# A change to a kernel

A Trainium2 kernel in Tile for eight cores. Each change is traced through the code before it is run; then its result is given, and at the end why.

## The inputs

From the reference program:

~~~python
kernel_name = 'mk_seq_postln_d1_jaxref_r4_fa5f1f'
~~~

The reference program's inputs, by name, type and shape, before any split over the cores:

~~~text
L0_attn_x: bfloat16 [8, 1024, 256]
L0_attn_Wq: bfloat16 [256, 256]
L0_attn_bq: bfloat16 [256]
L0_attn_Wdown: bfloat16 [256, 64]
L0_attn_bdown: bfloat16 [64]
L0_attn_Wup: bfloat16 [64, 512]
L0_attn_bup: bfloat16 [512]
L0_attn_Wout: bfloat16 [256, 256]
L0_attn_bout: bfloat16 [256]
L0_ffn_w_router: bfloat16 [256]
L0_ffn_W1: bfloat16 [256, 1024]
L0_ffn_b1: bfloat16 [1024]
L0_ffn_W2: bfloat16 [1024, 256]
L0_ffn_b2: bfloat16 [256]
~~~

## The kernel

This version passes the check below. Lines that stand in the diff are not repeated here, as marked.

~~~python
import numpy as np
import concourse.bass as bass
import concourse.tile as tile
from concourse import mybir
from concourse.replica_groups import get_cc_xor_peer_info
F32 = mybir.dt.float32
BF16 = mybir.dt.bfloat16
ALU = mybir.AluOpType
ACTF = mybir.ActivationFunctionType
AX = mybir.AxisListType
ENG = mybir.EngineType
NB = 8
# ... lines 13 to 159 stand in the diff
        sig = keep.tile([128, NB], F32, name="sig")
        wsel = keep.tile([128, NB], F32, name="wsel")
        srow = keep.tile([1, NB, 128], F32, name="srow")
# ... lines 163 to 332 stand in the diff
                if rank == 0:
                    for b in group:
                        nc.sync.dma_start(out=out[b, 0:128, :], in_=zout[:, b, :])
                    total = 0
                    for r in range(1, 8):
                        total += bin(get_cc_xor_peer_info(arm.logical + r, r).peer_dma_mask).count("1")
                    for b in group:
                        cc.wait_inc(cc.sems[8 + b], total, acquire=[land[b][:]])
                        nc.sync.dma_start(out=out[b, 128:1024, :].rearrange("(r p) d -> p r d", p=128),
                                          in_=land[b][:, 1:8, :])
                else:
                    info = get_cc_xor_peer_info(arm.logical, rank)
                    for b in group:
# ... lines 346 to 354 stand in the diff
~~~

## The check

Each version is built for the chip and then run in the instruction-level simulator with its race detector on. The run must end, and the outputs must be finite and agree with the reference within bounds. A version can fail by a data race, a semaphore race, a deadlock, NaN or inf, wrong values, a read of memory that it has not written, or a refusal by the build. The simulator fills memory that was never written with NaN and refuses most reads of bytes that still belong to an earlier tile. Tile gives a tile its slot at its first write; tiles of one tag take their slots in the order in which the code first writes them, while other ready work may be reordered; a deadlock over slots is found when the kernel is built.

## Change 1, to the kernel above

~~~diff
--- before.py
+++ after.py
@@ -13,147 +13,22 @@
 D = 256
 H = 16
 F = 1024
-GROUPS = ((0, 1, 2, 3), (4, 5, 6, 7))
+GROUPS = ((0, 1, 2, 3), (4, 5), (6, 7))
 def input_shard_spec():
     return {"L0_attn_x": (None, ("core_a", "core_b", "hbm"), None)}
 def kernel(tc, ins, outs):
     nc = tc.nc
     x = ins["L0_attn_x"]
     out = outs[0]
-    pid = nc.gpsimd.partition_id()
     from contextlib import ExitStack
     with ExitStack() as es:
+        es.enter_context(tc.manual_schedule(engines={ENG.PE, ENG.Activation, ENG.DVE, ENG.Pool, ENG.SP}))
         const = es.enter_context(tc.tile_pool(name="const", bufs=1))
-        work = es.enter_context(tc.tile_pool(name="work", bufs=2))
+        work = es.enter_context(tc.tile_pool(name="work", bufs=3))
         keep = es.enter_context(tc.tile_pool(name="keep", bufs=1))
         small = es.enter_context(tc.tile_pool(name="small", bufs=4))
         ps = es.enter_context(tc.tile_pool(name="ps", bufs=1, space=bass.MemoryType.PSUM))
         x_sb = keep.tile([128, NB, D], BF16, name="x_sb")
-        nc.sync.dma_start(out=x_sb[:, 0:1, :], in_=x[0:1, :, :].rearrange("b t d -> t b d"))
-        wdown = const.tile([128, 2, 64], BF16, name="wdown")
-        nc.sync.dma_start(out=wdown[:], in_=ins["L0_attn_Wdown"][:, :].rearrange("(k p) c -> p k c", p=128))
-        wup = const.tile([64, 512], BF16, name="wup")
-        nc.sync.dma_start(out=wup[:], in_=ins["L0_attn_Wup"][:, :])
-        wq = const.tile([128, 2, D], BF16, name="wq")
-        nc.sync.dma_start(out=wq[:], in_=ins["L0_attn_Wq"][:, :].rearrange("(k p) c -> p k c", p=128))
-        wout = const.tile([128, 2, D], BF16, name="wout")
-        for k in range(2):
-            for d in range(8):
-                nc.scalar.dma_start(
-                    out=wout[16 * d:16 * d + 16, k, :],
-                    in_=ins["L0_attn_Wout"][:, :].rearrange("(h d) n -> d h n", d=16)[8 * k + d],
-                )
-        nc.sync.dma_start(out=x_sb[:, 1:8, :], in_=x[1:8, :, :].rearrange("b t d -> t b d"))
-        rows = const.tile([1, 6, 512], BF16, name="rows")
-        nc.sync.dma_start(out=rows[0:1, 0, 0:D], in_=ins["L0_attn_bq"][:].unsqueeze(0))
-        nc.sync.dma_start(out=rows[0:1, 1, :], in_=ins["L0_attn_bup"][:].unsqueeze(0))
-        nc.sync.dma_start(out=rows[0:1, 2, 0:D], in_=ins["L0_attn_bout"][:].unsqueeze(0))
-        nc.sync.dma_start(out=rows[0:1, 3, 0:D], in_=ins["L0_ffn_b2"][:].unsqueeze(0))
-        bdown = const.tile([64, 1], BF16, name="bdown")
-        nc.sync.dma_start(out=bdown[:], in_=ins["L0_attn_bdown"][:].unsqueeze(1))
-        wr_b = const.tile([128, D], BF16, name="wr_b")
-        nc.sync.dma_start(out=wr_b[:], in_=ins["L0_ffn_w_router"][:].unsqueeze(0).to_broadcast([128, D]))
-        wr_c = const.tile([128, 2], BF16, name="wr_c")
-        nc.sync.dma_start(out=wr_c[:], in_=ins["L0_ffn_w_router"][:].rearrange("(k p) -> p k", p=128),
-                          allow_slow_non_contiguous=True)
-        w1 = const.tile([128, 2, F], BF16, name="w1")
-        nc.sync.dma_start(out=w1[:], in_=ins["L0_ffn_W1"][:, :].rearrange("(k p) c -> p k c", p=128))
-        w2 = const.tile([128, 8, D], BF16, name="w2")
-        nc.sync.dma_start(out=w2[:], in_=ins["L0_ffn_W2"][:, :].rearrange("(k p) c -> p k c", p=128))
-        b1c = const.tile([128, 8], BF16, name="b1c")
-        nc.sync.dma_start(out=b1c[:], in_=ins["L0_ffn_b1"][:].rearrange("(k p) -> p k", p=128),
-                          allow_slow_non_contiguous=True)
-        ident = const.tile([128, 128], BF16, name="ident")
-        nc.gpsimd.memset(ident[:], 0.0)
-        nc.gpsimd.affine_select(out=ident[:], in_=ident[:], pattern=[[-1, 128]], compare_op=ALU.not_equal,
-                                fill=1.0, base=0, channel_multiplier=1)
-        identf = const.tile([128, 128], F32, name="identf")
-        nc.gpsimd.tensor_copy(out=identf[:], in_=ident[:])
-        jst = const.tile([128, 32], BF16, name="jst")
-        with nc.allow_low_precision("0/1 sums"):
-            nc.vector.tensor_reduce(out=jst[:], in_=ident[:].rearrange("p (i m) -> p m i", i=4), axis=AX.X, op=ALU.add)
-        e0 = const.tile([128, 128], BF16, name="e0")
-        nc.gpsimd.memset(e0[:], 0.0)
-        nc.gpsimd.memset(e0[0:1, :], 1.0)
-        mhalf = const.tile([128, 1], F32, name="mhalf")
-        nc.gpsimd.memset(mhalf[:], -0.5)
-        tall = const.tile([128, 1920], BF16, name="tall")
-        nc.gpsimd.memset(tall[:], 0.0)
-        nc.gpsimd.affine_select(out=tall[:], in_=tall[:], pattern=[[1, 1920]], compare_op=ALU.is_ge,
-                                fill=-1e-30, base=-896, channel_multiplier=-1)
-        tie = const.tile([128, 1024], BF16, name="tie")
-        nc.gpsimd.tensor_copy(out=tie[:], in_=tall[:, bass.ds(896 - pid * 128, 1024)])
-        sw = const.tile([128, 1], F32, name="sw")
-        nc.vector.tensor_reduce(out=sw[:], in_=wr_b[:], axis=AX.X, op=ALU.add)
-        wall = const.tile([128, 2, 4, 192], BF16, name="wall")
-        for k in range(2):
-            nc.vector.tensor_copy(
-                out=wall[:, k, :, 0:64].rearrange("p q (h d) -> p q h d", d=4),
-                in_=wq[:, k, :].rearrange("p (h q d) -> p q h d", q=4, d=4))
-        wdt_ps = ps.tile([128, 2, 128], BF16, name="wdt_ps", tag="t")
-        for k in range(2):
-            nc.tensor.transpose(wdt_ps[0:64, k, :], wdown[:, k, :], ident[:])
-        wdt = const.tile([64, 2, 128], BF16, name="wdt")
-        nc.vector.tensor_copy(out=wdt[:], in_=wdt_ps[0:64, :, :])
-        bias_all = const.tile([128, 4, 192], BF16, name="bias_all")
-        nc.gpsimd.memset(bias_all[:], 0.0)
-        for k in range(2):
-            cps = ps.tile([128, 512], F32, name="cps", tag="h", bufs=2)
-            nc.tensor.matmul(cps[:], wdt[:, k, :], wup[:], start=True, stop=True)
-            src = cps[:].rearrange("p (g two d) -> p g two d", two=2, d=16)
-            for q in range(4):
-                nc.vector.tensor_copy(
-                    out=wall[:, k, q, 64:128].rearrange("p (g d) -> p g d", d=4),
-                    in_=src[:, :, 0, 4 * q:4 * q + 4])
-                nc.vector.tensor_copy(
-                    out=wall[:, k, q, 128:192].rearrange("p (g d) -> p g d", d=16),
-                    in_=src[:, 4 * q:4 * q + 4, 1, :])
-        bps = ps.tile([128, 512], F32, name="bps", tag="h", bufs=2)
-        nc.tensor.matmul(bps[0:1, :], bdown[:], wup[:], start=True, stop=True)
-        brow = const.tile([1, 512], F32, name="brow")
-        nc.vector.tensor_tensor(out=brow[:], in0=bps[0:1, :], in1=rows[0:1, 1, :], op=ALU.add)
-        bsrc = brow[:].rearrange("p (g two d) -> p g two d", two=2, d=16)
-        nc.vector.tensor_copy(out=bias_all[0:1, :, 0:64].rearrange("p q (h d) -> p q h d", d=4),
-                              in_=rows[0:1, 0, 0:D].rearrange("p (h q d) -> p q h d", q=4, d=4))
-        for q in range(4):
-            nc.vector.tensor_copy(out=bias_all[0:1, q, 64:128].rearrange("p (g d) -> p g d", d=4),
-                                  in_=bsrc[:, :, 0, 4 * q:4 * q + 4])
-            nc.vector.tensor_copy(out=bias_all[0:1, q, 128:192].rearrange("p (g d) -> p g d", d=16),
-                                  in_=bsrc[:, 4 * q:4 * q + 4, 1, :])
-        wox = const.tile([128, 2, 260], BF16, name="wox")
-        acc = const.tile([128, 2, 2], F32, name="acc")
-        lo = const.tile([128, 2, 2], F32, name="lo")
-        junk = const.tile([128, D], F32, name="junk")
-        for k in range(2):
-            nc.vector.tensor_copy(out=wox[:, k, 0:256], in_=wout[:, k, :])
-            nc.vector.scalar_tensor_tensor(out=junk[:], in0=wout[:, k, :], scalar=1.0, in1=wr_b[:],
-                                           op0=ALU.mult, op1=ALU.mult, accum_out=acc[:, k, 0:1])
-            nc.vector.tensor_reduce(out=acc[:, k, 1:2], in_=wout[:, k, :], axis=AX.X, op=ALU.add)
-        nc.vector.tensor_copy(out=wox[:, :, 256:258], in_=acc[:])
-        nc.vector.tensor_tensor(out=lo[:], in0=acc[:], in1=wox[:, :, 256:258], op=ALU.subtract)
-        nc.vector.tensor_copy(out=wox[:, :, 258:260], in_=lo[:])
-        xw = const.tile([128, 2, 260], BF16, name="xw")
-        nc.gpsimd.memset(xw[:], 0.0)
-        for k in range(2):
-            nc.gpsimd.tensor_copy(out=xw[:, k, 128 * k:128 * k + 128], in_=ident[:])
-            nc.gpsimd.tensor_copy(out=xw[:, k, 256:257], in_=wr_c[:, k:k + 1])
-            nc.gpsimd.memset(xw[:, k, 257:258], 1.0)
-        boutx = const.tile([128, 260], BF16, name="boutx")
-        nc.gpsimd.memset(boutx[:], 0.0)
-        bacc = const.tile([1, 2], F32, name="bacc")
-        blo = const.tile([1, 2], F32, name="blo")
-        nc.vector.tensor_copy(out=boutx[0:1, 0:256], in_=rows[0:1, 2, 0:D])
-        nc.vector.scalar_tensor_tensor(out=junk[0:1, :], in0=rows[0:1, 2, 0:D], scalar=1.0, in1=wr_b[0:1, :],
-                                       op0=ALU.mult, op1=ALU.mult, accum_out=bacc[:, 0:1])
-        nc.vector.tensor_reduce(out=bacc[:, 1:2], in_=rows[0:1, 2, 0:D], axis=AX.X, op=ALU.add)
-        nc.vector.tensor_copy(out=boutx[0:1, 256:258], in_=bacc[:])
-        nc.vector.tensor_tensor(out=blo[:], in0=bacc[:], in1=boutx[0:1, 256:258], op=ALU.subtract)
-        nc.vector.tensor_copy(out=boutx[0:1, 258:260], in_=blo[:])
-        b2x = const.tile([128, D], BF16, name="b2x")
-        nc.gpsimd.memset(b2x[:], 0.0)
-        nc.gpsimd.tensor_copy(out=b2x[0:1, :], in_=rows[0:1, 3, 0:D])
-        b1f = const.tile([128, 8], F32, name="b1f")
-        nc.gpsimd.tensor_copy(out=b1f[:], in_=b1c[:])
         x1 = keep.tile([128, NB, D], BF16, name="x1")
         x1t = keep.tile([128, 2, NB * 128], BF16, name="x1t")
         score = keep.tile([128, NB], F32, name="score")
@@ -163,170 +38,343 @@
         sgat = [keep.tile([1, 8, 128], F32, name=f"sgat{b}") for b in range(NB)]
         zout = keep.tile([128, NB, D], BF16, name="zout")
         land = [keep.tile([128, 8, D], BF16, name=f"land{b}") for b in range(NB)]
+        wdown = const.tile([128, 2, 64], BF16, name="wdown")
+        wup = const.tile([64, 512], BF16, name="wup")
+        wq = const.tile([128, 2, D], BF16, name="wq")
+        wout = const.tile([128, 2, D], BF16, name="wout")
+        rows = const.tile([1, 6, 512], BF16, name="rows")
+        bdown = const.tile([64, 1], BF16, name="bdown")
+        wr_b = const.tile([128, D], BF16, name="wr_b")
+        wr_c = const.tile([128, 2], BF16, name="wr_c")
+        w1 = const.tile([128, 2, F], BF16, name="w1")
+        w2 = const.tile([128, 8, D], BF16, name="w2")
+        b1c = const.tile([128, 8], BF16, name="b1c")
+        nc.sync.dma_start(out=wdown[:], in_=ins["L0_attn_Wdown"][:, :].rearrange("(k p) c -> p k c", p=128))
+        nc.scalar.dma_start(out=wup[:], in_=ins["L0_attn_Wup"][:, :])
+        nc.sync.dma_start(out=x_sb[:, 0:1, :], in_=x[0:1, :, :].rearrange("b t d -> t b d"))
+        nc.scalar.dma_start(out=wq[:], in_=ins["L0_attn_Wq"][:, :].rearrange("(k p) c -> p k c", p=128))
+        nc.sync.dma_start(out=bdown[:], in_=ins["L0_attn_bdown"][:].unsqueeze(1))
+        nc.sync.dma_start(out=rows[0:1, 1, :], in_=ins["L0_attn_bup"][:].unsqueeze(0))
+        nc.scalar.dma_start(out=rows[0:1, 0, 0:D], in_=ins["L0_attn_bq"][:].unsqueeze(0))
+        nc.sync.dma_start(out=x_sb[:, 1:8, :], in_=x[1:8, :, :].rearrange("b t d -> t b d"))
+        nc.sync.dma_start(out=wout[:], in_=ins["L0_attn_Wout"][:, :].rearrange("(k p) c -> p k c", p=128))
+        nc.sync.dma_start(out=wr_b[:], in_=ins["L0_ffn_w_router"][:].unsqueeze(0).to_broadcast([128, D]))
+        nc.sync.dma_start(out=rows[0:1, 2, 0:D], in_=ins["L0_attn_bout"][:].unsqueeze(0))
+        nc.sync.dma_start(out=wr_c[:], in_=ins["L0_ffn_w_router"][:].rearrange("(k p) -> p k", p=128),
+                          allow_slow_non_contiguous=True)
+        nc.sync.dma_start(out=w1[:], in_=ins["L0_ffn_W1"][:, :].rearrange("(k p) c -> p k c", p=128))
+        nc.sync.dma_start(out=b1c[:], in_=ins["L0_ffn_b1"][:].rearrange("(k p) -> p k", p=128),
+                          allow_slow_non_contiguous=True)
+        nc.sync.dma_start(out=w2[:], in_=ins["L0_ffn_W2"][:, :].rearrange("(k p) c -> p k c", p=128))
+        nc.sync.dma_start(out=rows[0:1, 3, 0:D], in_=ins["L0_ffn_b2"][:].unsqueeze(0))
+        ident = const.tile([128, 128], BF16, name="ident")
+        nc.gpsimd.memset(ident[:], 0.0)
+        nc.gpsimd.affine_select(out=ident[:], in_=ident[:], pattern=[[-1, 128]], compare_op=ALU.not_equal,
+                                fill=1.0, base=0, channel_multiplier=1)
+        e0 = const.tile([128, 128], BF16, name="e0")
+        nc.gpsimd.memset(e0[:], 0.0)
+        nc.gpsimd.memset(e0[0:1, :], 1.0)
+        bias_all = const.tile([128, 4, 192], BF16, name="bias_all")
+        nc.gpsimd.memset(bias_all[:], 0.0)
+        identf = const.tile([128, 128], F32, name="identf")
+        jst = const.tile([128, 32], BF16, name="jst")
+        tall = const.tile([128, 1920], BF16, name="tall")
+        tie = const.tile([128, 1024], BF16, name="tie")
+        sw = const.tile([128, 1], F32, name="sw")
+        wall = const.tile([128, 2, 4, 192], BF16, name="wall")
+        wdt = const.tile([64, 2, 128], BF16, name="wdt")
+        wox = const.tile([128, 2, 258], BF16, name="wox")
+        wlo = const.tile([128, 2, 2], BF16, name="wlo")
+        acc = const.tile([128, 2, 2], F32, name="acc")
+        junk = const.tile([128, D], F32, name="junk")
+        xw = const.tile([128, 2, 258], BF16, name="xw")
+        boutx = const.tile([128, 258], BF16, name="boutx")
+        boutlo = const.tile([128, 2], BF16, name="boutlo")
+        bacc = const.tile([1, 2], F32, name="bacc")
+        b2x = const.tile([128, D], BF16, name="b2x")
+        b1f = const.tile([128, 8], F32, name="b1f")
+        with nc.allow_low_precision("0/1 sums"):
+            nc.vector.tensor_reduce(out=jst[:], in_=ident[:].rearrange("p (i m) -> p m i", i=4), axis=AX.X, op=ALU.add)
+        tbank = ps.tile([128, 4, 2, 128], BF16, name="tbank", tag="t")
+        turn = [0]
+        def tps():
+            turn[0] += 1
+            return tbank[:, turn[0] % 4]
+        wdt_ps = tps()
+        for k in range(2):
+            nc.tensor.transpose(wdt_ps[0:64, k, :], wdown[:, k, :], ident[:])
+        nc.vector.tensor_copy(out=wdt[:], in_=wdt_ps[0:64, :, :])
+        bps = ps.tile([128, 512], F32, name="bps", tag="y")
+        for k in range(2):
+            cps = ps.tile([128, 512], F32, name="cps", tag="h", bufs=2)
+            nc.tensor.matmul(cps[:], wdt[:, k, :], wup[:], start=True, stop=True)
+            src = cps[:].rearrange("p (g two d) -> p g two d", two=2, d=16)
+            nc.vector.tensor_copy(
+                out=wall[:, k, :, 64:128].rearrange("p q (g d) -> p q g d", d=4),
+                in_=src[:, :, 0, :].rearrange("p g (q d) -> p q g d", d=4))
+            nc.scalar.copy(
+                out=wall[:, k, :, 128:192].rearrange("p q (g d) -> p q g d", d=16),
+                in_=src[:, :, 1, :].rearrange("p (q g) d -> p q g d", g=4))
+            nc.vector.tensor_copy(
+                out=wall[:, k, :, 0:64].rearrange("p q (h d) -> p q h d", d=4),
+                in_=wq[:, k, :].rearrange("p (h q d) -> p q h d", q=4, d=4))
+        nc.tensor.matmul(bps[0:1, :], bdown[:], wup[:], start=True, stop=False)
+        nc.tensor.matmul(bps[0:1, :], e0[0:1, 0:1], rows[0:1, 1, :], start=False, stop=True)
+        bsrc = bps[0:1, :].rearrange("p (g two d) -> p g two d", two=2, d=16)
+        nc.vector.tensor_copy(out=bias_all[0:1, :, 0:64].rearrange("p q (h d) -> p q h d", d=4),
+                              in_=rows[0:1, 0, 0:D].rearrange("p (h q d) -> p q h d", q=4, d=4))
+        nc.vector.tensor_copy(out=bias_all[0:1, :, 64:128].rearrange("p q (g d) -> p q g d", d=4),
+                              in_=bsrc[:, :, 0, :].rearrange("p g (q d) -> p q g d", d=4))
+        nc.scalar.copy(out=bias_all[0:1, :, 128:192].rearrange("p q (g d) -> p q g d", d=16),
+                       in_=bsrc[:, :, 1, :].rearrange("p (q g) d -> p q g d", g=4))
+        def late_constants():
+            nc.gpsimd.tensor_copy(out=identf[:], in_=ident[:])
+            nc.gpsimd.memset(xw[:], 0.0)
+            for k in range(2):
+                nc.gpsimd.tensor_copy(out=xw[:, k, 128 * k:128 * k + 128], in_=ident[:])
+                nc.gpsimd.tensor_copy(out=xw[:, k, 256:257], in_=wr_c[:, k:k + 1])
+                nc.gpsimd.memset(xw[:, k, 257:258], 1.0)
+            nc.gpsimd.memset(boutx[:], 0.0)
+            nc.gpsimd.memset(boutlo[:], 0.0)
+            for k in range(2):
+                nc.gpsimd.tensor_copy(out=wox[:, k, 0:256], in_=wout[:, k, :])
+                nc.vector.scalar_tensor_tensor(out=junk[:], in0=wout[:, k, :], scalar=1.0, in1=wr_b[:],
+                                               op0=ALU.mult, op1=ALU.mult, accum_out=acc[:, k, 0:1])
+                nc.vector.tensor_reduce(out=acc[:, k, 1:2], in_=wout[:, k, :], axis=AX.X, op=ALU.add)
+            nc.vector.tensor_copy(out=wox[:, :, 256:258], in_=acc[:])
+            nc.vector.tensor_tensor(out=wlo[:], in0=acc[:], in1=wox[:, :, 256:258], op=ALU.subtract)
+            nc.vector.tensor_reduce(out=sw[:], in_=wr_b[:], axis=AX.X, op=ALU.add)
+            nc.vector.tensor_scalar(out=sw[:], in0=sw[:], scalar1=16.0, scalar2=None, op0=ALU.mult)
+            nc.gpsimd.tensor_copy(out=boutx[0:1, 0:256], in_=rows[0:1, 2, 0:D])
+            nc.vector.scalar_tensor_tensor(out=junk[0:1, :], in0=rows[0:1, 2, 0:D], scalar=1.0, in1=wr_b[0:1, :],
+                                           op0=ALU.mult, op1=ALU.mult, accum_out=bacc[:, 0:1])
+            nc.vector.tensor_reduce(out=bacc[:, 1:2], in_=rows[0:1, 2, 0:D], axis=AX.X, op=ALU.add)
+            nc.vector.tensor_copy(out=boutx[0:1, 256:258], in_=bacc[:])
+            nc.vector.tensor_tensor(out=boutlo[0:1, :], in0=bacc[:], in1=boutx[0:1, 256:258], op=ALU.subtract)
+            pid = nc.gpsimd.partition_id()
+            nc.gpsimd.memset(tall[:], 0.0)
+            nc.gpsimd.affine_select(out=tall[:], in_=tall[:], pattern=[[1, 1920]], compare_op=ALU.is_ge,
+                                    fill=-1e-30, base=-896, channel_multiplier=-1)
+            nc.gpsimd.tensor_copy(out=tie[:], in_=tall[:, bass.ds(896 - pid * 128, 1024)])
+            nc.gpsimd.memset(b2x[:], 0.0)
+            nc.gpsimd.tensor_copy(out=b2x[0:1, :], in_=rows[0:1, 3, 0:D])
+            nc.gpsimd.tensor_copy(out=b1f[:], in_=b1c[:])
         cc = es.enter_context(tc.collective(
             replica_groups=[list(range(8))],
             shared_outs=[t[:] for t in sgat] + [t[:] for t in land], sems=16))
-        def stage_a(b):
-            xt_ps = ps.tile([128, 2, 128], BF16, name="xt_ps", tag="t")
+        T = [dict() for _ in range(NB)]
+        GP = 14
+        def a1(b):
+            t = T[b]
+            xt_ps = tps()
             for k in range(2):
                 nc.tensor.transpose(xt_ps[:, k, :], x_sb[:, b, 128 * k:128 * k + 128], ident[:])
-            xt = work.tile([128, 2, 128], BF16, name="xt")
-            nc.scalar.copy(out=xt[:], in_=xt_ps[:])
+            t["xt"] = xt = work.tile([128, 2, 128], BF16, name="xt", bufs=4)
+            nc.scalar.copy(out=xt[:], in_=xt_ps)
+        def a2(b):
+            t = T[b]
+            xt = t["xt"]
             qkv = ps.tile([128, 4, 256], F32, name="qkv", tag="qkv")
-            for q in range(4):
-                o = qkv[32 * q:32 * q + 32]
-                for half in range(2):
-                    nc.tensor.matmul(o[:, 2 * half:2 * half + 2, 0:192], e0[:, 0:32],
-                                     bias_all[:, q, :].unsqueeze(1).to_broadcast([128, 2, 192]),
-                                     start=True, stop=False, skip_group_check=True)
-            for i in range(4):
-                for k in range(2):
+            for k in range(2):
+                for i in range(4):
                     for q in range(4):
                         nc.tensor.matmul(qkv[32 * q:32 * q + 32, i, 0:192], xt[:, k, 32 * i:32 * i + 32],
-                                         wall[:, k, q, :], start=False, stop=(k == 1), skip_group_check=True)
-            qk = work.tile([128, 4, 2, 64], BF16, name="qk")
-            nc.scalar.copy(out=qk[:].rearrange("p i t c -> p i (t c)"), in_=qkv[:, :, 0:128])
-            v2 = work.tile([128, 4, 4, 16, 2], BF16, name="v2")
-            nc.scalar.copy(out=v2[:].rearrange("p g i d u -> p i g (d u)").rearrange("p i g (d u) -> p i g d u", u=2),
-                           in_=qkv[:, :, 128:192].rearrange("p i (g d) -> p i g d", d=16).unsqueeze(4)
-                           .to_broadcast([128, 4, 4, 16, 2]))
-            pqk = work.tile([128, 4, 16, 16, 4], BF16, name="pqk")
-            qv = qk[:, :, 0, :].rearrange("p i (h d) -> p i h d", d=4).unsqueeze(3).to_broadcast([128, 4, 16, 16, 4])
-            kv = qk[:, :, 1, :].rearrange("p i (g d) -> p i g d", d=4).unsqueeze(2).to_broadcast([128, 4, 16, 16, 4])
-            nc.vector.tensor_tensor(out=pqk[:], in0=qv, in1=kv, op=ALU.mult)
-            s_ps = ps.tile([128, 2, 256], F32, name="s_ps", tag="s")
+                                         wall[:, k, q, :], start=(k == 0), stop=False, skip_group_check=True)
+            for half in range(2):
+                for q in range(4):
+                    nc.tensor.matmul(qkv[32 * q:32 * q + 32, 2 * half:2 * half + 2, 0:192], e0[:, 0:32],
+                                     bias_all[:, q, :].unsqueeze(1).to_broadcast([128, 2, 192]),
+                                     start=False, stop=True, skip_group_check=True)
+            t["qkvs"] = qkvs = work.tile([128, 3, 4, 64], BF16, name="qkvs")
+            nc.scalar.copy(out=qkvs[:].rearrange("p s i c -> p i s c"),
+                           in_=qkv[:, :, 0:192].rearrange("p i (s c) -> p i s c", s=3))
+            t["v2"] = v2 = work.tile([128, 256, 2], BF16, name="v2")
+            nc.gpsimd.tensor_copy(out=v2[:], in_=qkvs[:, 2].rearrange("p i c -> p (i c)").unsqueeze(2)
+                                  .to_broadcast([128, 256, 2]))
+        def b1_(b):
+            t = T[b]
+            qkvs = t["qkvs"]
+            t["pqk"] = pqk = work.tile([128, 4, 16, 16, 4], BF16, name="pqk")
+            q_ = qkvs[:, 0].rearrange("p i (h d) -> p (i h) d", d=4)
+            k_ = qkvs[:, 1].rearrange("p i (g d) -> p i g d", d=4)
+            for eng, g0, g1 in ((nc.gpsimd, GP, 16), (nc.vector, 0, GP)):
+                n = g1 - g0
+                if n == 0:
+                    continue
+                eng.tensor_tensor(
+                    out=pqk[:, :, :, g0:g1, :],
+                    in0=q_.rearrange("p (i h) d -> p i h d", i=4).unsqueeze(3).to_broadcast([128, 4, 16, n, 4]),
+                    in1=k_[:, :, g0:g1, :].unsqueeze(2).to_broadcast([128, 4, 16, n, 4]), op=ALU.mult)
+        def b2_(b):
+            t = T[b]
+            pqk = t["pqk"]
+            t["s"] = s_ps = ps.tile([128, 2, 256], F32, name="s_ps", tag="s")
             pq = pqk[:].rearrange("p i h g d -> p i (h g) d")
             for j in range(4):
                 for i in range(4):
                     nc.tensor.matmul(s_ps[32 * i:32 * i + 32, 0, :], jst[:], pq[:, i, :, j],
                                      start=(j == 0), stop=(j == 3), skip_group_check=True)
-            ph = pqk[:].rearrange("p i h g d -> p (i h) g d")
             for j in range(4):
                 for q in range(4):
-                    nc.tensor.matmul(s_ps[32 * q:32 * q + 32, 1, :].rearrange("p (g r) -> p r g", g=4), jst[:],
-                                     ph[:, :, 4 * q:4 * q + 4, j],
+                    nc.tensor.matmul(s_ps[32 * q:32 * q + 32, 1, :].rearrange("p (i g h) -> p i h g", g=4, i=4), jst[:],
+                                     pqk[:, :, :, 4 * q:4 * q + 4, j],
                                      start=(j == 0), stop=False, skip_group_check=True)
-            nmax = small.tile([128, 16], BF16, name="nmax")
-            nc.vector.tensor_reduce(out=nmax[:], in_=s_ps[:, 0, :].rearrange("p (h g) -> p h g", g=16),
+        def c1(b):
+            t = T[b]
+            t["nmax"] = nmax = small.tile([128, 16], BF16, name="nmax")
+            nc.vector.tensor_reduce(out=nmax[:], in_=t["s"][:, 0, :].rearrange("p (h g) -> p h g", g=16),
                                     axis=AX.X, op=ALU.max, negate=True)
+        def c2(b):
+            t = T[b]
+            s_ps = t["s"]
             for i in range(4):
                 for q in range(4):
                     nc.tensor.matmul(
-                        s_ps[32 * q:32 * q + 32, 1, :].rearrange("p (g i h) -> p i h g", g=4, i=4)[:, i],
-                        ident[:, 32 * i:32 * i + 32], nmax[:].unsqueeze(2).to_broadcast([128, 16, 4]),
+                        s_ps[32 * q:32 * q + 32, 1, 64 * i:64 * i + 64].rearrange("p (g h) -> p g h", g=4),
+                        ident[:, 32 * i:32 * i + 32], t["nmax"][:].unsqueeze(1).to_broadcast([128, 4, 16]),
                         start=False, stop=True, skip_group_check=True)
-            e = work.tile([128, 4, 4, 16], BF16, name="e")
-            nc.scalar.activation(out=e[:].rearrange("p g i h -> p (g i h)"), in_=s_ps[:, 1, :], func=ACTF.Exp, scale=0.25)
-            pa = work.tile([128, 16, 16, 16], BF16, name="pa")
-            ev = e[:].rearrange("p g i h -> p (g i) h").unsqueeze(2).to_broadcast([128, 16, 16, 16])
-            ev = ev.rearrange("p a d (h u) -> p a d h u", u=2)
-            vv = v2[:].rearrange("p g i d u -> p (g i d) u").unsqueeze(2).to_broadcast([128, 256, 8, 2])
-            nc.vector.tensor_tensor(out=pa[:].rearrange("p a d h -> p (a d) h").rearrange("p a (h u) -> p a h u", u=2),
-                                    in0=ev.rearrange("p a d h u -> p (a d) h u") if False else
-                                    e[:].rearrange("p g i h -> p (g i) h").unsqueeze(2).to_broadcast([128, 16, 16, 16]),
-                                    in1=vv, op=ALU.mult)
-            o_ps = ps.tile([128, 272], F32, name="o_ps", tag="o")
+            t["e"] = e = work.tile([128, 4, 4, 16], BF16, name="e")
+            nc.scalar.activation(out=e[:].rearrange("p i g h -> p (i g h)"), in_=s_ps[:, 1, :], func=ACTF.Exp, scale=0.25)
+        def d1(b):
+            t = T[b]
+            t["pa"] = pa = work.tile([128, 16, 16, 16], BF16, name="pa")
+            ev = t["e"][:].rearrange("p i g h -> p (i g) h")
+            vv = t["v2"][:]
+            for eng, a0, a1_ in ((nc.gpsimd, GP, 16), (nc.vector, 0, GP)):
+                n = a1_ - a0
+                if n == 0:
+                    continue
+                eng.tensor_tensor(
+                    out=pa[:, a0:a1_].rearrange("p a d h -> p (a d) h").rearrange("p a (h u) -> p a h u", u=2),
+                    in0=ev[:, a0:a1_].unsqueeze(2).to_broadcast([128, n, 16, 16]),
+                    in1=vv[:, 16 * a0:16 * a1_, :].unsqueeze(2).to_broadcast([128, 16 * n, 8, 2]), op=ALU.mult)
+        def d2(b):
+            t = T[b]
+            t["o"] = o_ps = ps.tile([128, 272], F32, name="o_ps", tag="o")
             for j in range(4):
                 for i in range(4):
-                    nc.tensor.matmul(o_ps[32 * i:32 * i + 32, 256:272], jst[:], e[:, j, i, :],
+                    nc.tensor.matmul(o_ps[32 * i:32 * i + 32, 256:272], jst[:], t["e"][:, i, j, :],
                                      start=(j == 0), stop=(j == 3), skip_group_check=True)
             for j in range(4):
                 for i in range(4):
                     nc.tensor.matmul(o_ps[32 * i:32 * i + 32, 0:256], jst[:],
-                                     pa[:, 4 * j + i].rearrange("p d h -> p (d h)"),
+                                     t["pa"][:, 4 * i + j].rearrange("p d h -> p (d h)"),
                                      start=(j == 0), stop=(j == 3), skip_group_check=True)
+        def e1(b):
+            t = T[b]
+            o_ps = t["o"]
             rs = small.tile([128, 16], F32, name="rs")
             nc.vector.reciprocal(out=rs[:], in_=o_ps[:, 256:272])
-            on = work.tile([128, 16, 16], BF16, name="on")
-            nc.vector.tensor_tensor(out=on[:], in0=o_ps[:, 0:256].rearrange("p (d h) -> p d h", h=16),
+            t["on"] = on = work.tile([128, 256], BF16, name="on")
+            nc.vector.tensor_tensor(out=on[:].rearrange("p (h d) -> p d h", d=16),
+                                    in0=o_ps[:, 0:256].rearrange("p (d h) -> p d h", h=16),
                                     in1=rs[:].unsqueeze(1).to_broadcast([128, 16, 16]), op=ALU.mult)
-            ot_ps = ps.tile([128, 2, 128], BF16, name="ot_ps", tag="t")
-            for k in range(2):
-                nc.tensor.transpose(ot_ps[:, k, :], on[:, 8 * k:8 * k + 8, :].rearrange("p d h -> p (d h)"), ident[:])
+        def e2(b):
+            t = T[b]
+            ot_ps = tps()
+            for k in range(2):
+                nc.tensor.transpose(ot_ps[:, k, :], t["on"][:, 128 * k:128 * k + 128], ident[:])
             ot = work.tile([128, 2, 128], BF16, name="ot")
-            nc.scalar.copy(out=ot[:], in_=ot_ps[:])
-            y = ps.tile([128, 260], F32, name="y", tag="y")
-            nc.tensor.matmul(y[:], e0[:], boutx[:], start=True, stop=False)
-            for k in range(2):
-                nc.tensor.matmul(y[:], xt[:, k, :], xw[:, k, :], start=False, stop=False)
-            for k in range(2):
-                nc.tensor.matmul(y[:], ot[:, k, :], wox[:, k, :], start=False, stop=(k == 1))
-            c2 = small.tile([128, 2], F32, name="c2")
-            nc.vector.tensor_copy(out=c2[:], in_=y[:, 258:260])
-            c = small.tile([128, 2], F32, name="c")
-            nc.vector.tensor_tensor(out=c[:], in0=y[:, 256:258], in1=c2[:], op=ALU.add)
-            nmean = small.tile([128, 1], F32, name="nmean")
-            nc.vector.tensor_scalar(out=nmean[:], in0=c[:, 1:2], scalar1=-1.0 / D, scalar2=None, op0=ALU.mult)
+            nc.scalar.copy(out=ot[:], in_=ot_ps)
+            t["y"] = y = ps.tile([128, 512], F32, name="y", tag="y")
+            nc.tensor.matmul(y[:, 0:258], e0[:], boutx[:], start=True, stop=False, skip_group_check=True)
+            nc.tensor.matmul(y[:, 256:258], e0[:], boutlo[:], start=False, stop=False, skip_group_check=True)
+            for k in range(2):
+                nc.tensor.matmul(y[:, 0:258], t["xt"][:, k, :], xw[:, k, :], start=False, stop=False,
+                                 skip_group_check=True)
+            for k in range(2):
+                nc.tensor.matmul(y[:, 0:258], ot[:, k, :], wox[:, k, :], start=False, stop=False,
+                                 skip_group_check=True)
+                nc.tensor.matmul(y[:, 256:258], ot[:, k, :], wlo[:, k, :], start=False, stop=(k == 1),
+                                 skip_group_check=True)
+        def f1(b):
+            t = T[b]
+            y = t["y"]
+            t["nm"] = nm = small.tile([128, 1], F32, name="nm")
+            nc.vector.tensor_scalar(out=nm[:], in0=y[:, 257:258], scalar1=-1.0 / (16 * D), scalar2=None, op0=ALU.mult)
             sq = work.tile([128, D], BF16, name="sq")
-            ssq = small.tile([128, 1], F32, name="ssq")
-            nc.scalar.activation(out=sq[:], in_=y[:, 0:D], func=ACTF.Square, bias=nmean[:], accum_out=ssq[:])
-            var = small.tile([128, 1], F32, name="var")
-            nc.vector.tensor_scalar(out=var[:], in0=ssq[:], scalar1=1.0 / D, scalar2=1e-5, op0=ALU.mult, op1=ALU.add)
+            t["var"] = var = small.tile([128, 1], F32, name="var")
+            nc.scalar.activation(out=sq[:], in_=y[:, 0:D], func=ACTF.Square, bias=nm[:], scale=1.0 / 16, accum_out=var[:])
+            t["t1"] = t1 = small.tile([128, 1], F32, name="t1")
+            nc.vector.scalar_tensor_tensor(out=t1[:], in0=nm[:], scalar=sw[:], in1=y[:, 256:257],
+                                           op0=ALU.mult, op1=ALU.add)
+        def f2(b):
+            t = T[b]
+            y = t["y"]
             rstd = small.tile([128, 1], F32, name="rstd")
-            nc.gpsimd.tensor_tensor(out=rstd[:], in0=var[:], in1=mhalf[:], op=ALU.pow)
+            nc.vector.tensor_scalar(out=rstd[:], in0=t["var"][:], scalar1=1e-5, scalar2=-0.5, op0=ALU.add, op1=ALU.pow)
             nmr = small.tile([128, 1], F32, name="nmr")
-            nc.vector.tensor_scalar(out=nmr[:], in0=nmean[:], scalar1=rstd[:], scalar2=None, op0=ALU.mult)
+            nc.vector.tensor_scalar(out=nmr[:], in0=t["nm"][:], scalar1=rstd[:], scalar2=16.0, op0=ALU.mult, op1=ALU.mult)
+            nc.gpsimd.tensor_tensor(out=score[:, b:b + 1], in0=t["t1"][:], in1=rstd[:], op=ALU.mult)
             nc.scalar.activation(out=x1[:, b, :], in_=y[:, 0:D], func=ACTF.Identity, bias=nmr[:], scale=rstd[:])
-            t1 = small.tile([128, 1], F32, name="t1")
-            nc.vector.scalar_tensor_tensor(out=t1[:], in0=nmean[:], scalar=sw[:], in1=c[:, 0:1],
-                                           op0=ALU.mult, op1=ALU.add)
-            nc.vector.tensor_scalar(out=score[:, b:b + 1], in0=t1[:], scalar1=rstd[:], scalar2=None, op0=ALU.mult)
-            sr_ps = ps.tile([128, 512], F32, name="sr_ps", tag="t")
-            nc.tensor.matmul(sr_ps[0:1, 0:128], score[:, b:b + 1], identf[:], start=True, stop=True)
-            nc.vector.tensor_copy(out=srow[:, b, :], in_=sr_ps[0:1, 0:128])
+        def f3(b):
+            sr_ps = T[b]["y"][0:1, 384:512]
+            nc.tensor.matmul(sr_ps, score[:, b:b + 1], identf[:], start=True, stop=True, skip_group_check=True)
+            nc.scalar.copy(out=srow[:, b, :], in_=sr_ps)
             cc.remote_dma_broadcast_einops(sgat[b][:], srow[:, b, :], remote_sem=cc.sems[b], repeat="R p f -> S p R f")
+        def g1(b):
+            xt1_ps = tps()
+            for k in range(2):
+                nc.tensor.transpose(xt1_ps[:, k, :], x1[:, b, 128 * k:128 * k + 128], ident[:])
+            nc.scalar.copy(out=x1t[:, :, 128 * b:128 * b + 128], in_=xt1_ps)
+            th = small.tile([128, 1], F32, name="th")
+            nc.scalar.activation(out=th[:], in_=score[:, b:b + 1], func=ACTF.Tanh, scale=0.5)
+            nc.gpsimd.tensor_scalar(out=sig[:, b:b + 1], in0=th[:], scalar1=0.25, scalar2=0.25, op0=ALU.mult, op1=ALU.add)
+        def r0(b):
+            t = T[b]
             cc.wait_inc(cc.sems[b], 16, acquire=[sgat[b][:]])
-            es_ = small.tile([128, 1], F32, name="es_")
-            nc.scalar.activation(out=es_[:], in_=score[:, b:b + 1], func=ACTF.Exp, scale=-1.0)
-            nc.vector.tensor_scalar(out=es_[:], in0=es_[:], scalar1=2.0, scalar2=2.0, op0=ALU.mult,
-                                    op1=ALU.add)
-            nc.vector.reciprocal(out=sig[:, b:b + 1], in_=es_[:])
-            xt1_ps = ps.tile([128, 2, 128], BF16, name="xt1_ps", tag="t")
-            for k in range(2):
-                nc.tensor.transpose(xt1_ps[:, k, :], x1[:, b, 128 * k:128 * k + 128], ident[:])
-            nc.scalar.copy(out=x1t[:, :, 128 * b:128 * b + 128], in_=xt1_ps[:])
-        def rank_of(b):
-            sall = work.tile([128, 1024], F32, name="sall")
+            t["sall"] = sall = work.tile([128, 1024], F32, name="sall")
             nc.sync.dma_start(out=sall[:], in_=sgat[b][:].rearrange("p r f -> p (r f)").unsqueeze(1).to_broadcast([1, 128, 1024]))
+        def r1(b):
+            t = T[b]
             cmpj = work.tile([128, 1024], BF16, name="cmpj")
             rank = small.tile([128, 1], F32, name="rank")
-            nc.vector.scalar_tensor_tensor(out=cmpj[:], in0=sall[:], scalar=score[:, b:b + 1], in1=tie[:],
+            nc.vector.scalar_tensor_tensor(out=cmpj[:], in0=t["sall"][:], scalar=score[:, b:b + 1], in1=tie[:],
                                            op0=ALU.subtract, op1=ALU.is_gt, accum_out=rank[:])
             nc.vector.scalar_tensor_tensor(out=wsel[:, b:b + 1], in0=rank[:], scalar=511.5, in1=sig[:, b:b + 1],
                                            op0=ALU.is_lt, op1=ALU.mult)
-        def ffn(group):
+        HT = {}
+        def w1_(group, fbs):
             n = 128 * len(group)
             c0 = 128 * group[0]
-            ht = work.tile([128, 8, 512], BF16, name="ht")
-            for fb in range(8):
+            if group not in HT:
+                HT[group] = work.tile([128, 8, 512], BF16, name="ht")
+            ht = HT[group]
+            for fb in fbs:
                 h_ps = ps.tile([128, 512], F32, name="h_ps", tag="h", bufs=2)
                 for k in range(2):
                     nc.tensor.matmul(h_ps[:, 0:n], w1[:, k, 128 * fb:128 * fb + 128], x1t[:, k, c0:c0 + n],
                                      start=(k == 0), stop=(k == 1))
                 nc.scalar.activation(out=ht[:, fb, 0:n], in_=h_ps[:, 0:n], func=ACTF.Gelu_apprx_tanh,
                                      bias=b1f[:, fb:fb + 1])
-            for gi, b in enumerate(group):
-                p = ps.tile([128, 260], F32, name="p", tag="y")
-                nc.tensor.matmul(p[:, 0:D], e0[:], b2x[:], start=True, stop=False)
-                for fb in range(8):
-                    nc.tensor.matmul(p[:, 0:D], ht[:, fb, 128 * gi:128 * gi + 128], w2[:, fb, :],
-                                     start=False, stop=(fb == 7))
-                z = work.tile([128, D], F32, name="z")
-                zs = small.tile([128, 1], F32, name="zs")
-                nc.vector.scalar_tensor_tensor(out=z[:], in0=p[:, 0:D], scalar=wsel[:, b:b + 1], in1=x1[:, b, :],
-                                               op0=ALU.mult, op1=ALU.add, accum_out=zs[:])
-                nm = small.tile([128, 1], F32, name="nm")
-                nc.vector.tensor_scalar(out=nm[:], in0=zs[:], scalar1=-1.0 / D, scalar2=None, op0=ALU.mult)
-                sq2 = work.tile([128, D], BF16, name="sq2")
-                ssq2 = small.tile([128, 1], F32, name="ssq2")
-                nc.scalar.activation(out=sq2[:], in_=z[:], func=ACTF.Square, bias=nm[:], accum_out=ssq2[:])
-                var2 = small.tile([128, 1], F32, name="var2")
-                nc.vector.tensor_scalar(out=var2[:], in0=ssq2[:], scalar1=1.0 / D, scalar2=0.25e-5,
-                                        op0=ALU.mult, op1=ALU.add)
-                rstd2 = small.tile([128, 1], F32, name="rstd2")
-                nc.gpsimd.tensor_tensor(out=rstd2[:], in0=var2[:], in1=mhalf[:], op=ALU.pow)
-                nc.vector.tensor_scalar(out=zout[:, b, :], in0=z[:], scalar1=nm[:], scalar2=rstd2[:],
-                                        op0=ALU.add, op1=ALU.mult)
+        def w2_(group, gi):
+            b = group[gi]
+            ht = HT[group]
+            p = ps.tile([128, 512], F32, name="p", tag="h", bufs=2)
+            nc.tensor.matmul(p[:, 0:D], e0[:], b2x[:], start=True, stop=False)
+            for fb in range(8):
+                nc.tensor.matmul(p[:, 0:D], ht[:, fb, 128 * gi:128 * gi + 128], w2[:, fb, :],
+                                 start=False, stop=(fb == 7))
+            T[b]["p"] = p
+        def z1(b):
+            t = T[b]
+            t["z"] = z = work.tile([128, D], F32, name="z")
+            zs = small.tile([128, 1], F32, name="zs")
+            nc.vector.scalar_tensor_tensor(out=z[:], in0=t["p"][:, 0:D], scalar=wsel[:, b:b + 1], in1=x1[:, b, :],
+                                           op0=ALU.mult, op1=ALU.add, accum_out=zs[:])
+            t["nm2"] = nm = small.tile([128, 1], F32, name="nm2")
+            nc.vector.tensor_scalar(out=nm[:], in0=zs[:], scalar1=-1.0 / (16 * D), scalar2=None, op0=ALU.mult)
+            sq2 = work.tile([128, D], BF16, name="sq2")
+            t["var2"] = var2 = small.tile([128, 1], F32, name="var2")
+            nc.scalar.activation(out=sq2[:], in_=z[:], func=ACTF.Square, bias=nm[:], scale=1.0 / 16, accum_out=var2[:])
+            t["nm3"] = nm3 = small.tile([128, 1], F32, name="nm3")
+            nc.vector.tensor_scalar(out=nm3[:], in0=zs[:], scalar1=-1.0 / D, scalar2=None, op0=ALU.mult)
+        def z2(b):
+            t = T[b]
+            rstd2 = small.tile([128, 1], F32, name="rstd2")
+            nc.vector.tensor_scalar(out=rstd2[:], in0=t["var2"][:], scalar1=0.25e-5, scalar2=-0.5, op0=ALU.add, op1=ALU.pow)
+            nc.vector.tensor_scalar(out=zout[:, b, :], in0=t["z"][:], scalar1=t["nm3"][:], scalar2=rstd2[:],
+                                    op0=ALU.add, op1=ALU.mult)
         def send(group):
             for arm in tc.SwitchCoreId([ENG.Pool, ENG.SP], n=128):
                 rank = arm.logical % 8
@@ -346,9 +394,57 @@
                         cc.remote_dma(land[b][:, rank, :], zout[:, b, :], remote_sem=cc.sems[8 + b],
                                       pid=info.peer_pid, routing_id=info.peer_routing_id,
                                       dma_engine_mask=info.peer_dma_mask)
-        for group in GROUPS:
-            for b in group:
-                stage_a(b)
-                rank_of(b)
-            ffn(group)
+        def ok(b):
+            return 0 <= b < NB
+        a1(0)
+        a2(0)
+        for t in range(NB + 5):
+            if ok(t - 2):
+                d2(t - 2)
+            if ok(t - 1):
+                c2(t - 1)
+            if ok(t + 1):
+                a1(t + 1)
+            if ok(t):
+                b1_(t)
+            if t == 0:
+                late_constants()
+            if ok(t - 2):
+                e1(t - 2)
+            if ok(t - 3):
+                f2(t - 3)
+            if ok(t + 1):
+                a2(t + 1)
+            if ok(t - 3):
+                f3(t - 3)
+            if ok(t):
+                b2_(t)
+            if ok(t - 1):
+                d1(t - 1)
+            if ok(t - 2):
+                e2(t - 2)
+            if ok(t - 3):
+                g1(t - 3)
+            if ok(t):
+                c1(t)
+            if ok(t - 2):
+                f1(t - 2)
+            if ok(t - 4):
+                r0(t - 4)
+            if ok(t - 5):
+                r1(t - 5)
+            if t == NB:
+                w1_(GROUPS[0], range(8))
+                for gi in range(4):
+                    w2_(GROUPS[0], gi)
+                    z1(gi)
+                    z2(gi)
+                send(GROUPS[0])
+        r1(7)
+        for group in GROUPS[1:]:
+            w1_(group, range(8))
+            for gi in range(len(group)):
+                w2_(group, gi)
+                z1(group[gi])
+                z2(group[gi])
             send(group)
~~~

### Trace

1. Hunks in the diff's order.
 - `GROUPS` becomes (0..3), (4,5), (6,7); `manual_schedule` covers five engines; `work` goes to 3 buffers.
 - The constants are reordered. `wout` is loaded in natural (h d) row order. `wox`, `xw` and `boutx` shrink to 258 columns, with the residuals in `wlo` and `boutlo`.
 - `tbank` is one tile of four transpose slots (tag `t`). `bps` moves to tag `y`.
 - `stage_a` is split into `a1` to `g1`, `rank_of` into `r0` and `r1`, and `ffn` into `w1_`, `w2_`, `z1`, `z2`.
 - In `qkv` the bias matmuls move from first to last, and the loops turn from i,k,q to k,i,q with `start=(k == 0)`.
 - `e` and `pa` are indexed i,g, and part of the products goes to gpsimd.
 - The driver is a 13-trip pipeline with the first send inside it.

2. PSUM space. `tbank` is 4*2*128*2 = 2048 bytes, one bank. `h` is 2, `y` 1, `qkv` 4*256*4 = 4096 bytes, 2 banks, `s` 1, `o` 1088 bytes, 1. The sum is 8 banks, which fits.

3. Slots of the pipeline. Does `xt` survive? At trip t `a1(t + 1)` is written while `e2(t - 2)` still has to read, so t-2, t-1, t and t+1 are alive: four, and the line says `bufs=4`. `v2` at trip t writes t+1 over t-2, whose reader `d1(t-2)` ran at trip t-1; three suffice. `y` has one slot: `f2(t-3)` and `f3(t-3)` come before `e2(t-2)` in the trip. `s`: `c2(t-1)` precedes `b2_(t)`. `o`: `d2` and `e1` are in one trip. `sall` keeps two alive of three. No slot cycle is found.

4. Setup PSUM. `bps` takes `start=True, stop=False` with `bdown`, then `e0[0:1, 0:1]` times `rows[0:1, 1, :]` with `start=False`. No other start reaches that bank between them, since `cps` is tag `h`. The sum is whole. `rows` 0 and 1 are loaded before their readers.

5. `qkv` in `a2`. The tile is [128, 4, 256] F32, so i=0 and i=1 lie in the first 2 KiB bank (columns 0:192 and 256:448), and i=2 and i=3 in the second. Is it harmless to open each i with its own start? The PSUM page of the Trainium skill states that a first matmul clears the written bits over the whole 2 KiB bank for the quadrants it writes, and that a matmul without that flag overwrites where the bit is clear.
 - k=0, i=0, q=0: start on partitions 0..31, bank 0. Columns 0:192 hold P(0,k0), bits set.
 - k=0, i=1, q=0: start on the same quadrant and bank. All bits are cleared, 256:448 is written and its bits set. The data of columns 0:192 stays, but its bits are clear.
 - k=0, i=2 then i=3: the same in bank 1.
 - k=1, i=0, q=0: `start=False`, bits clear, so P(0,k1) overwrites P(0,k0). The first half of the contraction is lost.
 - k=1, i=1: bits set, so it adds correctly.
 - k=1, i=2 is overwritten like i=0; i=3 adds.
 The other quadrants behave alike.

6. Does the bias repair it? The `half` loops use `start=False, stop=True`; by then all the bits are set, so the bias is added to whatever is there. It cannot restore P(0,k0). The old order opened each bank once in each quadrant with a bias matmul over both i of that half, and used `start=False` on everything after. `skip_group_check=True` leaves no visible check that objects. TensorE completes its matmuls in program order, so the loss occurs on every schedule.

7. What follows from it: for tokens 0..31 and 64..95 of each block, q, k and v miss the contraction over `x_sb` columns 0..127. The numbers stay finite, because the columns are written. Exp takes finite arguments, and `rs` is the reciprocal of sums of exponentials. The wrong attention enters `y`, then `score`, `rank` and `wsel`, so router choices near the 511.5 cut can flip as well.

8. Other shared banks. In `b2_` half 0 completes j=0..3 before the first start of half 1; its data stays for `c1`, and half 1's bits are set when `c2` adds. In `d2`, columns 256:272 finish before 0:256 starts. In `e2` only one start falls on `y`, and the columns 256:258 add. The start of `f3` on 384:512 comes after `y` is complete, and clears bits only. Nothing accumulates in `tbank`.

9. Layouts. `wall` 128:192 uses "(q g) d", so `qkvs[:, 2]` flattened is (i g d), matching `e` as [i, g, h] and `pa[:, 4 * i + j]`. `on` is written through "p (h d) -> p d h", matching the natural `wout`. In `c2` columns 64*i..64*i+64 are (g h), matching the "(i g h)" view. These agree.

10. Algebra. Square with scale 1/16 and `nm` = -sum/4096 gives the variance directly; `sw` times 16 and `nmr` times 16 compensate. 0.25*tanh(s/2)+0.25 is half the sigmoid, as before. `z1` keeps `nm3` for the unscaled mean. Correct.

11. Engine operands. In the pipeline's stages the gpsimd compute reads `qkvs`, `e`, `v2`, `t1`, `rstd`, `th`, all SBUF. The DVE instructions take at most one PSUM tensor each. Legal.

12. Semaphores and sends. `r0(b)` waits one trip after `f3(b)` has broadcast. At t=8 `r1(3)` precedes `w1_`/`z1` of group 0, and `g1` has reached 5. Rank 0 waits for the land of group 0 after its `f3(5)`; the peers' group 0 needs nothing later from rank 0. Sems 8+b are used once per b. `r1(7)` runs at t=12 and again after the loop, rewriting the same values while `sall` is unreplaced. No cycle shows. The unprinted lines of `send` are not judged.

13. Weighing: the cleared bits of step 5 are certain on every schedule and raise no error of their own; nothing else found stops the run earlier. The forecast is a run that ends with finite outputs that miss the reference, unless the damage to half the tokens' projections stays within the bounds, which is unlikely.

Verdict before the run: it gives wrong values (chance of passing: 6 in 100).

### Result

The version was refused by the build.

~~~text
ValueError: Not enough space for pool "keep" with 84.09375 kb per partition, max_allocated=0 in MemoryType.SB. There was 63.90625 kb per partition left
Pool allocated at kernel.py:36
~~~

## Trying a fix

The message says that pool `keep` needs 84.09375 kb per partition where 63.90625 kb are left. The printed tiles of `keep` sum to exactly that need. In front of it, `const` takes about 34 kb. `work` takes 110 kb: 36 kb of tiles times `bufs=3`, plus 2 kb for the four `xt`. The changed line is `work` from 2 to 3 buffers, which triples `pqk`, `pa` and `ht` at 8 kb each. A repair must free 20.19 kb, plus 1.875 kb for `small`. Two buffers cover the lifetimes of `pqk`, `pa`, `ht` and `cmpj`, whereas `v2` needs three, so the pool's default stays. Separately, the cleared `qkv` bits of step 5 would show next; only the first start in each bank and quadrant may remain.

~~~diff
--- before.py
+++ after.py
@@ -180,5 +180,5 @@
                     for q in range(4):
                         nc.tensor.matmul(qkv[32 * q:32 * q + 32, i, 0:192], xt[:, k, 32 * i:32 * i + 32],
-                                         wall[:, k, q, :], start=(k == 0), stop=False, skip_group_check=True)
+                                         wall[:, k, q, :], start=(k == 0 and i % 2 == 0), stop=False, skip_group_check=True)
             for half in range(2):
                 for q in range(4):
@@ -195,5 +195,5 @@
             t = T[b]
             qkvs = t["qkvs"]
-            t["pqk"] = pqk = work.tile([128, 4, 16, 16, 4], BF16, name="pqk")
+            t["pqk"] = pqk = work.tile([128, 4, 16, 16, 4], BF16, name="pqk", bufs=2)
             q_ = qkvs[:, 0].rearrange("p i (h d) -> p (i h) d", d=4)
             k_ = qkvs[:, 1].rearrange("p i (g d) -> p i g d", d=4)
@@ -238,5 +238,5 @@
         def d1(b):
             t = T[b]
-            t["pa"] = pa = work.tile([128, 16, 16, 16], BF16, name="pa")
+            t["pa"] = pa = work.tile([128, 16, 16, 16], BF16, name="pa", bufs=2)
             ev = t["e"][:].rearrange("p i g h -> p (i g) h")
             vv = t["v2"][:]
@@ -328,5 +328,5 @@
         def r1(b):
             t = T[b]
-            cmpj = work.tile([128, 1024], BF16, name="cmpj")
+            cmpj = work.tile([128, 1024], BF16, name="cmpj", bufs=2)
             rank = small.tile([128, 1], F32, name="rank")
             nc.vector.scalar_tensor_tensor(out=cmpj[:], in0=t["sall"][:], scalar=score[:, b:b + 1], in1=tie[:],
@@ -339,5 +339,5 @@
             c0 = 128 * group[0]
             if group not in HT:
-                HT[group] = work.tile([128, 8, 512], BF16, name="ht")
+                HT[group] = work.tile([128, 8, 512], BF16, name="ht", bufs=2)
             ht = HT[group]
             for fb in fbs:
~~~

The four tiles free 26 kb, so `keep` and `small` fit with about 3.9 kb over, unless the collective takes more. Each of the four has at most one tile alive in the code's order, so no slot cycle arises. In `qkv`, i=0 and i=2 clear their banks; i=1 and i=3 find clear bits, overwrite, and then all four add. The remaining risk is a fault in the long pipeline or the sends that the refusal hid. Chance of passing: 77 in 100.

The patched version stopped with an error in the simulator.

~~~text
concourse.bass_interp.WorkerFailure: Worker process crashed during simulation: 1 (exit code 1), 2 (exit code 1), 3 (exit code 1), 4 (exit code 1), 5 (exit code 1), 6 (exit code 1), 7 (exit code 1), 8 (exit code 1)
Worker 1 raised NotImplementedError: DVE TensorScalarPtr out=[dt.float32@rstd_719_set:[[1, 128], [1, 1]]] in=[dt.float32@var_653_set:[[1, 128], [1, 1]], 0.00001, -0.5] op0=AluOpType.add reverse0=False op1=AluOpType.pow reverse1=False apply_transpose=False is_tensor_scalar_addr=False is_scalar_tensor_tensor=False is_tensor_tensor_scan=False negate_second_output=False  update:S[DVE_88]+=2 layer=timed_kernel: pow has no VectorE implementation on trn2 (neuron-cc rejects it); use GpSimd
(The other workers' errors are in this exception's `raised`, and on stderr.)
~~~

### A second try, on top of the first

The run shows that the space fault is gone: the version was built and simulated. Another fault that it hid now shows. The message, from worker 1, names a DVE tensor-scalar writing `rstd` from `var` with 0.00001 and -0.5, `op1` pow, and says that pow has no VectorE implementation on trn2. That is the `rstd` line in `f2`, where the change fused the add and the power on `nc.vector`. The kernel before it added the epsilon on VectorE and took the power on gpsimd against the constant `mhalf`, which the change removed. `z2` makes the same slip for `rstd2`. A repair has to take the power off VectorE in both, and gpsimd can supply it. The earlier tensor-tensor form with `mhalf` is chosen because the check has already passed it.

~~~diff
--- before.py
+++ after.py
@@ -75,4 +75,6 @@
         nc.gpsimd.memset(e0[:], 0.0)
         nc.gpsimd.memset(e0[0:1, :], 1.0)
+        mhalf = const.tile([128, 1], F32, name="mhalf")
+        nc.gpsimd.memset(mhalf[:], -0.5)
         bias_all = const.tile([128, 4, 192], BF16, name="bias_all")
         nc.gpsimd.memset(bias_all[:], 0.0)
@@ -303,5 +305,6 @@
             y = t["y"]
             rstd = small.tile([128, 1], F32, name="rstd")
-            nc.vector.tensor_scalar(out=rstd[:], in0=t["var"][:], scalar1=1e-5, scalar2=-0.5, op0=ALU.add, op1=ALU.pow)
+            nc.vector.tensor_scalar(out=t["var"][:], in0=t["var"][:], scalar1=1e-5, scalar2=None, op0=ALU.add)
+            nc.gpsimd.tensor_tensor(out=rstd[:], in0=t["var"][:], in1=mhalf[:], op=ALU.pow)
             nmr = small.tile([128, 1], F32, name="nmr")
             nc.vector.tensor_scalar(out=nmr[:], in0=t["nm"][:], scalar1=rstd[:], scalar2=16.0, op0=ALU.mult, op1=ALU.mult)
@@ -373,5 +376,6 @@
             t = T[b]
             rstd2 = small.tile([128, 1], F32, name="rstd2")
-            nc.vector.tensor_scalar(out=rstd2[:], in0=t["var2"][:], scalar1=0.25e-5, scalar2=-0.5, op0=ALU.add, op1=ALU.pow)
+            nc.vector.tensor_scalar(out=t["var2"][:], in0=t["var2"][:], scalar1=0.25e-5, scalar2=None, op0=ALU.add)
+            nc.gpsimd.tensor_tensor(out=rstd2[:], in0=t["var2"][:], in1=mhalf[:], op=ALU.pow)
             nc.vector.tensor_scalar(out=zout[:, b, :], in0=t["z"][:], scalar1=t["nm3"][:], scalar2=rstd2[:],
                                     op0=ALU.add, op1=ALU.mult)
~~~

No pow is left on VectorE. The epsilon is added in place in `var` and `var2`, which have no other reader, so the sums stay the same and no further slot is taken. `mhalf` costs a few bytes of the roughly 3.9 kb over, and its memset precedes every reader in Pool order. The stages after the first `f2`, namely ranking, FFN and sends, have not yet run and may hide a further fault. Chance of passing: 82 in 100.

The patched version passed the check.

The run confirms that the patched version, not run on a chip, passes. It cures the refusal and the VectorE power, giving up the third buffers of `pqk`, `pa`, `ht` and `cmpj` and the fused add and power. No run tested the `qkv` hunk alone. In the first try, "which triples" is false: the count rose from two to three. "would show next" is also false: `f2` stops the simulation earlier.

## Why change 1 failed

Every pool in SBUF draws on one room per partition, roughly 208 KiB by the SBUF page of the Trainium skill, and a tile takes its own `bufs` or else the pool's. `work` at `bufs=2` had protected the earlier kernel.

Two more faults stood behind the refusal. The simulator's message gives the rule for the first: pow has no VectorE implementation on trn2, and GpSimd is the engine for it. The gpsimd power with `mhalf` had protected the earlier lines, in both layer norms. The second is the cleared bits of `qkv`, by the rule in step 5; the bias matmul that opened each bank once in each quadrant had protected those sums.

On a chip. The build refuses this version, so no program exists and nothing reaches a chip.

The trace in hindsight. Step 2's "The sum is 8 banks, which fits." is true, but of PSUM only. No step added up SBUF, though step 1 had noted that "`work` goes to 3 buffers". The printed shapes gave the answer: `work` 110 KiB, `const` about 34 and `keep` about 84 make about 228 KiB against about 208.

Step 11 checked where the operands lie and how many come from PSUM, and then said "Legal." It did not ask whether the engine has the operation. `op1=ALU.pow` on `nc.vector`, in `f2` and `z2`, is not legal there, and the first try's run stopped on it.

Steps 5 and 6 found a third fault. The code and the PSUM page support it, and the patched version does not have it, but no run showed the wrong values. Step 13's forecast of "a run that ends with finite outputs that miss the reference", and the verdict of wrong values, were false: the build refuses the version, and with the room made the simulation stops at the power.

Step 12 said that `r0(b)` and rank 0 wait. Here `cc.wait_inc` only declares a count, and this core's later DMAs on `sgat[b]` or `land[b]` wait for it. The step also spoke of unprinted lines of `send`, but the kernel and the diff together print all of them.

To carry over. When a change raises the default `bufs` of an SBUF pool, count each tag of that pool once, at its largest tile, times its own `bufs` or else the new count, and add the other SBUF pools that are open at the same time, before tracing any dataflow. A PSUM bank count says nothing about this total. When a change moves an operation to another engine, check that the engine has it, as well as where its operands lie.
